# A change to a kernel

A Trainium2 kernel in raw Bass. Each change is traced through the code before it is run; then its result is given, and at the end why.

## The inputs

The reference program's inputs, by name, type and shape:

~~~text
x: float32 [16, 256, 2048]
ctx_4096: float32 [16, 256, 2048]
L0_xattn_Wq: float32 [512, 256]
L0_xattn_Wk: float32 [512, 256]
L0_xattn_Wv: float32 [512, 256]
L0_xattn_Wo: float32 [256, 512]
L0_xattn_bo: float32 [256]
L0_xattn_g: float32 [1, 256, 1]
L0_ffn_W_res: float32 [16, 2048]
L0_ffn_W_pre: float32 [4, 2048]
L0_ffn_W_post: float32 [4, 2048]
L0_ffn_H_res_base: float32 [4, 4]
L0_ffn_H_pre_base: float32 [4]
L0_ffn_H_post_base: float32 [4]
L0_ffn_gate: float32 [1]
L0_ffn_W_branch: float32 [512, 512]
~~~

## The kernel

This version passes the check below. Parts that the changes do not touch are left out, as marked.

~~~python
from contextlib import ExitStack
import concourse.bass as bass
from concourse import mybir
ALU = mybir.AluOpType
ACT = mybir.ActivationFunctionType
AX_X = mybir.AxisListType.X
F32 = mybir.dt.float32
F32R = mybir.dt.float32r
P = 128
BANK = 512
LN_EPS = 1e-5
NORM_FLOOR = 1e-12
STREAMS = 4
SINKHORN_ITERS = 50
SINKHORN_TAU = 0.1
# ... lines 16 to 22 stand in the diff
    def wait_ge(self, sem, value):
        if value > self.got.get(sem, 0):
            self.got[sem] = value
            self.engine.wait_ge(sem, value)
def xattn_ffn(nc, x, ctx, ctx_t, x_t, wq_t, wk_t, wv_t, wo_t, bo, g, w_maps_t, base, gate, w_branch, x2_spill, out):
    NB, C, N = x.shape
    HID = wq_t.shape[1]
    CT = C // P
    NT = N // P
    DT = HID // P
    HEADS = HID // DIM_HEAD
    NQ = N // BANK
    PER = NT // NQ
    COLS = N // STREAMS
    KT = COLS // P
    MAPS = w_maps_t.shape[1]
    RES = STREAMS * STREAMS
    TMAX = max(GROUPS) * CT
    FIRST = [sum(GROUPS[:n]) for n in range(len(GROUPS))]
    GROUP_OF = [n for n, size in enumerate(GROUPS) for _ in range(size)]
# ... lines 43 to 46 left out
    QB = 3
    def keys_of(b):
        return [(half, b, r, i) for r in range(DT) for half in "AB" for i in range(NQ)]
    def places_of(b):
        return keys_of(b) + [("Q", b, i) for i in range(STEPS)]
    order_of_places = [p for b in range(NB) for p in places_of(b)]
    place_ahead = dict(zip(order_of_places[1:], order_of_places))
    TAIL = ("T", NB)
    tasks = {}
    def put(place, *task):
        tasks.setdefault(place, []).append(task)
    for b in range(NB):
        keys = keys_of(b)
        if b:
            put(keys[0], "norm", b - 1)
            put(keys[3], "logits", b - 1)
        for i in range(NQ):
            put(keys[5 + i], "stat", b, i)
            put(keys[8 + 2 * i], "xmap", b, i)
        put(keys[9], "mean", b)
        put(keys[12], "center", b)
        put(keys[18], "wq", b)
        if b + 1 < NB:
            put(keys[16], "load", b + 1)
# ... lines 71 to 91 stand in the diff
    def use_tb(place, *name):
        TB[name] = len(TB)
        tb_at.setdefault(place, []).append(name)
        mine = SCALAR_READS if name[0] in ("fg", "pre", "y") else VECTOR_READS
# ... lines 96 to 104 stand in the diff
        if kind == "A":
            r, i = place[2:]
            if r >= 2 and i < 3:
                use_tb(place, "chain", b, r - 2, i)
            use_tb_behind(place)
            if r >= 1 and i >= 2:
                use_tb(place, "fg", b * FG + (r - 1) * NQ + i - 2)
        elif kind == "B":
            r, i = place[2:]
            if r >= 1 and i < 2:
                use_tb(place, "fg", b * FG + (r - 1) * NQ + i + 2)
            if r == DT - 1 and i >= 1:
                use_tb(place, "fg", b * FG + r * NQ + i - 1)
            use_tb_behind(place)
        else:
            i = place[2]
            if i < 3:
                use_tb(place, "chain", b, DT - 2, i)
            if 2 <= i < 5:
                use_tb(place, "chain", b, DT - 1, i - 2)
            if i == 0:
                use_tb(place, "fg", b * FG + DT * NQ - 1)
            if 4 <= i < NT + 4:
                use_tb(place, "fg", b * FG + DT * NQ + i - 4)
            use_tb_behind(place)
    use_tb_behind(TAIL)
    tb_names = list(TB)
    stack = ExitStack()
    with stack:
        def sb(name, shape, dt=F32):
            return stack.enter_context(nc.sbuf_tensor(name, shape, dt))
        def sem(name):
            return stack.enter_context(nc.semaphore(name))
        s_const = sem("s_const")
# ... lines 139 to 146 stand in the diff
        s_ctx = [sem(f"s_ctx{i}") for i in range(NQ)]
        s_ctxt = [sem(f"s_ctxt{i}") for i in range(NQ)]
        s_xt = [sem(f"s_xt{i}") for i in range(NQ)]
        s_xm = sem("s_xm")
        s_kl = sem("s_kl")
        s_kmax = sem("s_kmax")
        s_kneg = sem("s_kneg")
        s_kexp = sem("s_kexp")
        s_ksum = sem("s_ksum")
        s_tb = sem("s_tb")
        s_tba = sem("s_tba")
        s_tbv = sem("s_tbv")
        s_use = sem("s_use")
        s_kcr = sem("s_kcr")
        s_ql = sem("s_ql")
        s_qmax = sem("s_qmax")
        s_qsub = sem("s_qsub")
# ... lines 164 to 184 left out
        s_xpa = sem("s_xpa")
        s_xp = sem("s_xp")
        s_ma = sem("s_ma")
        s_md = sem("s_md")
# ... lines 189 to 191 left out
        wb = sb("wb", [P, KT, COLS])
# ... lines 193 to 196 left out
        ident = sb("ident", [P, P])
        head_mask = sb("head_mask", [P, P])
        bo_heads = sb("bo_heads", [P, C])
        base_rows = sb("base_rows", [P, MAPS])
        gcol = sb("gcol", [P, CT])
        gates = sb("gates", [P, 4])
        x_sb = [sb(f"x_sb{i}", [P, CT, N]) for i in range(2)]
        x_tr = sb("x_tr", [P, NT, C])
        ctx_sb = [sb(f"ctx_sb{i}", [P, CT, N]) for i in range(2)]
        ctxt = sb("ctxt", [P, NT, C])
        k_exp = sb("k_exp", [P, N])
        turned = [sb(f"turned{i}", [P, BANK]) for i in range(3)]
        chain_raw = sb("chain_raw", [P, C])
        chain_t = sb("chain_t", [P, C])
        chain_m = sb("chain_m", [P, P])
        merged = sb("merged", [P, DT, C])
        q_sb = [sb(f"q_sb{i}", [P, 2, HID]) for i in range(QB)]
# ... lines 214 to 221 stand in the diff
        mv1 = sb("mv1", [P, CT, 2])
        mv2 = sb("mv2", [P, CT, 2])
        r1 = sb("r1", [P, CT])
        neg_m1 = sb("neg_m1", [P, CT])
        var1 = sb("var1", [P, CT])
        var2 = sb("var2", [P, 2, CT])
        half_power = sb("half_power", [P, CT])
        neg_m2 = sb("neg_m2", [P, CT])
        rr = sb("rr", [P, CT])
        qmax = sb("qmax", [P, 2, HEADS])
        qhalf = sb("qhalf", [P, 2 * HEADS, DIM_HEAD // 2])
        qsum = sb("qsum", [P, 2, 2, 2 * HEADS])
        kmax = sb("kmax", [P, 1 + NQ])
        ksum = sb("ksum", [P, NQ + 2])
        nrm = sb("nrm", [P, 2, 3, 2])
        raw = sb("raw", [P, CT, MAPS])
        lg = sb("lg", [P, 2 * TMAX, MAPS])
        r2_all = sb("r2_all", [P, NB * CT])
# ... lines 240 to 247 stand in the diff
        tb = [stack.enter_context(nc.psum_tensor(f"tb{i}", [P, BANK], F32)) for i in range(2)]
        kc_bank = stack.enter_context(nc.psum_tensor("kc_bank", [P, BANK], F32))
        misc = stack.enter_context(nc.psum_tensor("misc", [P, BANK], F32))
        x_maps = [misc[:, ct * MAPS:(ct + 1) * MAPS] for ct in range(CT)]
        on_maps = [misc[:, (CT + ct) * MAPS:(CT + ct + 1) * MAPS] for ct in range(CT)]
        def kl_count(b, dt, i):
            return (b * DT + dt) * NQ + i + 1
        def slot(b):
            return GROUP_OF[b] % 2 * TMAX + (b - FIRST[GROUP_OF[b]]) * CT
        def tile_in_group(tile):
            return tile - FIRST[GROUP_OF[tile // CT]] * CT
        def quarter(i):
            return slice(i * BANK, (i + 1) * BANK)
        def quarter_tiles(i):
            return slice(i * PER, (i + 1) * PER)
        def wait_read(w, n):
            name = tb_names[n]
# ... lines 265 to 268 left out
        def sync_program(e):
            w = Passed(e)
            small = [
                (bo_heads[:], bo.rearrange("(a c) -> a c", a=1).broadcast_to([P, C])),
                (base_rows[:], base.rearrange("(a m) -> a m", a=1).broadcast_to([P, MAPS])),
                (gcol[:], g),
                (gates[:, 0:1], gate.rearrange("(a c) -> a c", a=1).broadcast_to([P, 1])),
# ... lines 276 to 299 left out
            def load_x(b, i):
                if b:
                    w.wait_ge(s_x[i], b * 16)
                if b >= 2:
                    w.wait_ge(s_spill[i], (b - 1) * 16)
                    w.wait_ge(s_rst, (b - 2) * NQ + i + 1)
                nc.sync.dma_start(x_sb[b % 2][:, :, quarter(i)],
                                  x[b].rearrange("(t p) n -> p t n", p=P)[:, :, quarter(i)]).then_inc(s_x[i], 16)
            def spill(b, i):
                w.wait_ge(s_res, (b * PAIRS + 2 * i + 2) * CT)
                nc.sync.dma_start(x2_spill[b].rearrange("(t p) n -> p t n", p=P)[:, :, quarter(i)],
                                  x_sb[b % 2][:, :, quarter(i)]).then_inc(s_spill[i], 16)
            def behind(place):
                for task in tasks.get(place, ()):
                    if task[0] == "load":
                        for i in range(NQ):
                            load_x(task[1], i)
                            load_x_t(task[1], i)
                            load_ctx(task[1], i)
# ... lines 319 to 334 stand in the diff
                    load_ctx(0, 0)
                d, s = small[i]
                nc.sync.dma_start(d, s).then_inc(s_small[i], 16)
                if i == first:
                    for p in range(1, NQ):
                        load_ctx(0, p)
            for p in range(NQ):
                load_ctxt(0, p)
                load_x(0, p)
                load_x_t(0, p)
            for b in range(NB):
                for place in keys_of(b):
                    behind(place)
                for i in range(STEPS):
                    if b + 1 < NB and 4 <= i < 4 + NQ:
                        load_ctxt(b + 1, i - 4)
                    if i >= 12 and (i - 12) % 4 == 0:
# ... lines 352 to 359 stand in the diff
            w = Passed(e)
            def take_tb(*name):
                n = TB[name]
                if n >= 2:
                    wait_read(w, n - 2)
                return tb[n % 2]
            def key_logits(b, dt, i):
                if dt:
                    w.wait_ge(s_kexp, kl_count(b, dt - 1, i))
                else:
                    w.wait_ge(s_small[7], 16)
                    w.wait_ge(s_ctx[i], (b + 1) * 16)
                    if b and i < 2:
                        w.wait_ge(s_qsub, (b - 1) * NT + NT - 1 + i)
                    elif b:
                        w.wait_ge(s_scl, ((b - 1) * PAIRS + PAIRS - 3 + i) * 2)
                for ct in range(CT):
# ... lines 377 to 379 left out
            def key_transpose(b, dt, i):
# ... lines 381 to 384 left out
                for j in range(PER):
                    at = (i * PER + j) * P
                    t = nc.tensor.transpose(bank[:, j * P:(j + 1) * P], k_exp[:, at:at + P], ident[:])
                t.then_inc(s_tb, 1)
            def key_context(b, dt, i):
# ... lines 390 to 392 left out
                elif i == 0 and b:
# ... lines 394 to 402 left out
            def chain(b, dt, k):
# ... lines 404 to 409 left out
                elif k == 1:
# ... lines 411 to 455 left out
            def return_pair(b, p):
# ... lines 457 to 462 left out
                for ct in range(CT):
                    for j in range(2):
                        at = ct * 2 * P + j * P
                        nc.tensor.transpose(kc_bank[:, at:at + P], on[j][:, ct * P:(ct + 1) * P], ident[:])
                for j in range(2):
                    for ct in range(CT):
                        t = nc.tensor.matmul(on_maps[ct], on[j][:, ct * P:(ct + 1) * P], wmap[:, 2 * p + j, :], start=False,
                                             stop=p == PAIRS - 1 and j == 1 and ct == CT - 1)
                t.then_inc(s_ret, 1)
            def maps_of_x(b, q):
                w.wait_ge(s_xt[q], (b + 1) * 16)
                if q == 0:
                    w.wait_ge(s_small[4], 16)
                    w.wait_ge(s_lg, b)
                    w.wait_ge(s_ready, 6)
                for j in range(PER):
                    for ct in range(CT):
                        t = nc.tensor.matmul(x_maps[ct], x_tr[:, q * PER + j, ct * P:(ct + 1) * P], wmap[:, q * PER + j, :],
                                             start=q == 0 and j == 0 and ct == 0, stop=False)
                t.then_inc(s_xm, 1)
            def behind(place):
# ... lines 484 to 497 stand in the diff
                        w.wait_ge(s_tba, SCALAR_READS["pre", tile])
                        for k in range(KT):
                            t = nc.tensor.matmul(bank[:], pre_t[:, k * P:(k + 1) * P], wb[:, k, :], start=k == 0,
                                                 stop=k == KT - 1)
                        t.then_inc(s_tb, 1)
            w.wait_ge(s_const, 6)
            w.wait_ge(s_small[4], 16)
            for nt in range(NT):
                t = nc.tensor.matmul(misc[:, 0:MAPS], chain_t[:, 0:P], wmap[:, nt, :], start=nt == 0, stop=nt == NT - 1)
            t.then_inc(s_wsum, 1)
            for b in range(NB):
                for r in range(DT):
                    for i in range(NQ):
                        if r or not b:
                            key_logits(b, r, i)
                        if r >= 2 and i < 3:
# ... lines 514 to 526 left out
                for i in range(STEPS):
# ... lines 528 to 543 left out
                    if b + 1 < NB and i in (16, 17, 21, 23):
                        key_logits(b + 1, 0, (16, 17, 21, 23).index(i))
# ... lines 546 to 548 left out
            behind(TAIL)
        def vector_program(e):
            w = Passed(e)
            w.wait_ge(s_small[0], 16)
            nc.vector.tensor_scalar(bo_heads[:], bo_heads[:], 1.0 / HEADS, None, ALU.mult).then_inc(s_ready, 1)
            w.wait_ge(s_small[2], 16)
            nc.vector.tensor_scalar(gcol[:], gcol[:], float(C) ** 0.5, None, ALU.mult).then_inc(s_ready, 1)
            w.wait_ge(s_sig, 1)
            nc.vector.tensor_scalar(gates[:, 1:2], gates[:, 1:2], 1.0, None, ALU.add).then_inc(s_ready, 1)
# ... lines 558 to 560 left out
            nc.vector.tensor_scalar(gates[:, 3:4], gates[:, 2:3], -1.0, 1.0, ALU.mult, ALU.add).then_inc(s_ready, 1)
# ... lines 562 to 569 left out
            def chain_bank(b, dt, k):
# ... lines 571 to 576 left out
                elif k == 1:
                    w.wait_ge(s_const, 5)
                    nc.vector.tensor_tensor(chain_m[:], bank[:, 0:P], head_mask[:], ALU.mult).then_inc(s_tbv, 1)
                else:
                    if b:
                        w.wait_ge(s_use, b * FG)
                    nc.vector.tensor_tensor(merged[:, dt, :], bank[:, 0:C], bo_heads[:], ALU.add).then_inc(s_tbv, 1)
# ... lines 584 to 592 left out
            def key_sum(b, dt):
                n = b * DT + dt
                w.wait_ge(s_kexp, kl_count(b, dt, NQ - 1))
                nc.vector.tensor_reduce(ksum[:, NQ:NQ + 1], ksum[:, 0:NQ], AX_X, ALU.add).then_inc(s_ksum, 1)
                w.wait_ge(s_ksum, 2 * n + 1)
                nc.vector.reciprocal(ksum[:, NQ + 1:NQ + 2], ksum[:, NQ:NQ + 1]).then_inc(s_ksum, 1)
            def context_out(b, dt):
# ... lines 600 to 604 left out
                nc.vector.tensor_scalar(chain_raw[:], kc_bank[:, 0:C], ksum[:, NQ + 1:NQ + 2], None,
                                        ALU.mult).then_inc(s_kcr, 1)
            def quarter_stats(target, b, i):
                for ct in range(CT):
                    t = nc.vector.bn_stats(target[:, ct, i, :], x_sb[b % 2][:, ct, quarter(i)])
                return t
            def row_stats(target, source):
                for ct in range(CT):
                    t = nc.vector.bn_aggr(target[:, ct, :], source[:, ct, :, :].rearrange("p a b -> p (a b)"))
# ... lines 614 to 617 left out
            def first_mean(b):
# ... lines 619 to 625 left out
                nc.vector.tensor_scalar(neg_m1[:], mv1[:, :, 0], -1.0, None, ALU.mult).then_inc(s_st, 1)
                nc.vector.tensor_scalar(var1[:], mv1[:, :, 1], LN_EPS, None, ALU.add).then_inc(s_st, 1)
            def norm_rows(b):
# ... lines 629 to 635 left out
                nc.vector.tensor_scalar(var2[:, 0, :], mv2[:, :, 1], LN_EPS, None, ALU.add).then_inc(s_n2, 1)
                nc.vector.tensor_scalar(var2[:, 1, :], mv2[:, :, 1], 1.0 + RMS_EPS, RMS_EPS * LN_EPS, ALU.mult,
                                        ALU.add).then_inc(s_n2, 1)
                nc.vector.tensor_tensor(neg_m2[:], neg_m1[:], mv2[:, :, 0], ALU.subtract).then_inc(s_n2, 1)
                nc.vector.tensor_scalar(m1_all[:, rows], neg_m1[:], -1.0, None, ALU.mult).then_inc(s_n2, 1)
                w.wait_ge(s_r2, 2 * b + 1)
                nc.vector.scalar_tensor_tensor(out=nmur_all[:, rows], in0=mv2[:, :, 0], scalar=-1.0, in1=r2_all[:, rows],
                                               op0=ALU.mult, op1=ALU.mult).then_inc(s_n2, 1)
            def logits(b):
# ... lines 645 to 652 left out
                for ct in range(CT):
                    t = nc.vector.scalar_tensor_tensor(out=raw[:, ct, :], in0=on_maps[ct], scalar=gcol[:, ct:ct + 1],
                                                       in1=raw[:, ct, :], op0=ALU.mult, op1=ALU.add)
                t.then_inc(s_lgs, 1)
                w.wait_ge(s_lgs, 3 * b + 2)
                for ct in range(CT):
                    t = nc.vector.scalar_tensor_tensor(out=raw[:, ct, :], in0=wsum[:], scalar=neg_m2[:, ct:ct + 1],
                                                       in1=raw[:, ct, :], op0=ALU.mult, op1=ALU.add)
                t.then_inc(s_lgs, 1)
                w.wait_ge(s_lgs, 3 * b + 3)
                for ct in range(CT):
                    t = nc.vector.scalar_tensor_tensor(out=lg[:, slot(b) + ct, :], in0=raw[:, ct, :], scalar=rr[:, ct:ct + 1],
                                                       in1=base_rows[:], op0=ALU.mult, op1=ALU.add)
# ... lines 666 to 671 left out
            def query_subtract(b, i):
# ... lines 673 to 675 left out
                if p >= QB:
                    last = (p - QB) * 2 + 1
                    w.wait_ge(s_tb, TB["fg", last // NT * FG + DT * NQ + last % NT] + 1)
                nc.vector.tensor_tensor(q_sb[p % QB][:, i % 2, :].rearrange(heads, d=DIM_HEAD),
                                        big[i % 2].rearrange(heads, d=DIM_HEAD),
                                        qmax[:, i % 2, :].unsqueeze(2).broadcast_to([P, HEADS, DIM_HEAD]),
                                        ALU.subtract).then_inc(s_qsub, 1)
            def query_sum(b, p):
                n = b * PAIRS + p
                w.wait_ge(s_half, n + 1)
                nc.vector.tensor_reduce(qsum[:, p % 2, 0, :], qhalf[:], AX_X, ALU.add).then_inc(s_qsum, 1)
# ... lines 687 to 697 left out
            def residual_pair(b, p):
# ... lines 699 to 702 left out
                for ct in range(CT):
                    nc.vector.scalar_tensor_tensor(
                        out=x_sb[b % 2][:, ct, cols], in0=kc_bank[:, ct * 2 * P:(ct + 1) * 2 * P], scalar=gcol[:, ct:ct + 1],
                        in1=x_sb[b % 2][:, ct, cols], op0=ALU.mult, op1=ALU.add).then_inc(s_res, 1)
                if p % 2:
                    w.wait_ge(s_res, (n + 1) * 2)
                    if b:
                        w.wait_ge(s_n2, 6 * b - 5)
                    quarter_stats(stats2, b, p // 2).then_inc(s_rst, 1)
            skd = [0]
            def step(instruction):
                instruction.then_inc(s_skd, 1)
                skd[0] += 1
                w.wait_ge(s_skd, skd[0])
            def sinkhorn(gr):
                T = GROUPS[gr] * CT
                first = FIRST[gr]
# ... lines 720 to 728 stand in the diff
                    return v.unsqueeze(3).broadcast_to([P, T, STREAMS, STREAMS])
                def by_column(m):
                    return m.rearrange("p t i j -> p t j i")
# ... lines 732 to 740 stand in the diff
                step(nc.vector.tensor_tensor(skp, skz, over_i(skr), ALU.subtract))
                yield
                w.wait_ge(s_ska, acts + 1)
                step(nc.vector.tensor_reduce(ska, skp, AX_X, ALU.add))
                yield
                w.wait_ge(s_ska, acts + 2)
                step(nc.vector.scalar_tensor_tensor(out=sku, in0=ska, scalar=-1.0, in1=skr, op0=ALU.mult,
                                                    op1=ALU.subtract))
                step(nc.vector.tensor_tensor(skw, skz, over_i(sku), ALU.add))
                step(nc.vector.tensor_reduce(skr, by_column(skw), AX_X, ALU.max))
                step(nc.vector.tensor_tensor(skp, skw, over_j(skr), ALU.subtract))
                yield
                w.wait_ge(s_ska, acts + 3)
                step(nc.vector.tensor_reduce(ska, by_column(skp), AX_X, ALU.add))
                yield
                w.wait_ge(s_ska, acts + 4)
                step(nc.vector.scalar_tensor_tensor(out=skv, in0=ska, scalar=-1.0, in1=skr, op0=ALU.mult,
                                                    op1=ALU.subtract))
                step(nc.vector.tensor_tensor(skw, skz, over_i(sku), ALU.add))
                step(nc.vector.tensor_tensor(skw, skw, over_j(skv), ALU.add))
# ... lines 761 to 763 left out
                while done < SINKHORN_ITERS:
                    w.wait_ge(s_ska, acts)
                    rounds = min(REFRESH, SINKHORN_ITERS - done)
                    for r in range(rounds):
                        if r:
                            step(nc.vector.tensor_tensor(skw, skp, over_j(skb), ALU.mult))
                        step(nc.vector.tensor_reduce(skr, skw if r else skp, AX_X, ALU.add))
                        step(nc.vector.reciprocal(ska, skr))
                        yield
                        step(nc.vector.tensor_tensor(skw, skp, over_i(ska), ALU.mult))
                        step(nc.vector.tensor_reduce(skr, by_column(skw), AX_X, ALU.add))
                        step(nc.vector.reciprocal(skb, skr))
                        yield
                    done += rounds
                    w.wait_ge(s_ska, acts + 1)
                    step(nc.vector.tensor_tensor(sku, sku, skr, ALU.add))
                    yield
                    w.wait_ge(s_ska, acts + 2)
                    step(nc.vector.tensor_tensor(skv, skv, skr, ALU.add))
                    step(nc.vector.tensor_tensor(skw, skz, over_i(sku), ALU.add))
                    step(nc.vector.tensor_tensor(skw, skw, over_j(skv), ALU.add))
                    yield
                    acts += 3
# ... lines 787 to 801 stand in the diff
                    yield
                    w.wait_ge(s_ska, acts + 1 + k)
                    step(nc.vector.tensor_reduce(soft[:, :, 0], target, AX_X, ALU.add))
                    step(nc.vector.reciprocal(soft[:, :, 1], soft[:, :, 0]))
                    step(nc.vector.tensor_tensor(target, target, over_streams(soft[:, :, 1]), ALU.mult))
                    if k == 0:
                        step(nc.vector.tensor_tensor(target, target, over_streams(r2_all[:, tiles]), ALU.mult))
                    yield
            running = {}
            def add_stream(tile, i, j):
                t = tile_in_group(tile)
# ... lines 813 to 844 stand in the diff
                        norm_rows(task[1])
                    elif task[0] == "logits":
                        logits(task[1])
                    elif task[0] == "stat":
                        first_stats(*task[1:])
                    elif task[0] == "mean":
                        first_mean(task[1])
                    elif task[0] == "sink":
                        gr = task[1]
                        if gr not in running:
                            running[gr] = sinkhorn(gr)
                        next(running[gr], None)
                    elif task[0] == "mix":
                        mix(*task[1:])
            for b in range(NB):
                for r in range(DT):
                    for i in range(NQ):
# ... lines 862 to 876 left out
                for i in range(STEPS):
# ... lines 878 to 891 left out
                    if b + 1 < NB and i in (17, 18, 22, 24):
                        key_max(b + 1, 0, (17, 18, 22, 24).index(i))
                    behind(place)
                if b + 1 < NB:
                    key_max_all(b + 1, 0)
            read_banks(order_of_places[-1])
            behind(TAIL)
        SK_ACTS = 5 + 3 * -(-(SINKHORN_ITERS - 1) // REFRESH) + 2
        def scalar_program(e):
            w = Passed(e)
            def key_exp(b, dt, i):
# ... lines 903 to 907 left out
                nc.scalar.activation(k_exp[:, i * BANK:(i + 1) * BANK], big[i], ACT.Exp, bias=kmax[:, 0:1],
# ... lines 909 to 930 left out
            def scale_pair(b, p):
# ... lines 932 to 935 left out
                    w.wait_ge(s_ret, n)
                for j in range(2):
                    nc.scalar.activation(on[j][:], big[2 + k][:, j * C:(j + 1) * C], ACT.Copy,
                                         scale=nrm[:, k, 2, j:j + 1]).then_inc(s_scl, 1)
            def pre_out(tile):
                n = TB["pre", tile]
                w.wait_ge(s_tb, n + 1)
                if tile:
                    w.wait_ge(s_tb, TB["y", tile - 1] + 1)
                nc.scalar.copy(pre_t[:], tb[n % 2][:]).then_inc(s_tba, 1)
            def y_out(tile):
                n = TB["y", tile]
                w.wait_ge(s_tb, n + 1)
                nc.scalar.copy(y_sb[:], tb[n % 2][:]).then_inc(s_tba, 1)
            SK_STEPS = 3 + 1 + 4 + 1 + 3 + sum(
                6 * min(REFRESH, SINKHORN_ITERS - d) - 1 + 4 for d in range(1, SINKHORN_ITERS, REFRESH)) + 7 + 11
# ... lines 952 to 958 stand in the diff
                d = gr * SK_STEPS + 3
                function(skp, skp, ACT.Exp, d)
                yield
                d += 1
                function(ska, ska, ACT.Ln, d)
                yield
                d += 4
                function(skp, skp, ACT.Exp, d)
                yield
                d += 1
                function(ska, ska, ACT.Ln, d)
                yield
                d += 3
                function(skp, skw, ACT.Exp, d)
                yield
                done = 1
                while done < SINKHORN_ITERS:
# ... lines 976 to 980 left out
                    function(skr, ska, ACT.Ln, d)
                    yield
                    d += 1
                    function(skr, skb, ACT.Ln, d)
                    yield
                    d += 3
                    function(skp, skw, ACT.Exp, d)
                    yield
                yield
                d += 9
                function(pre, pre, ACT.Exp, d)
                yield
                yield
                d += 6
                function(post, post, ACT.Exp, d)
                yield
                yield
            running = {}
            def steps_through(tile):
# ... lines 1000 to 1031 stand in the diff
                        gr = task[1]
                        if gr not in running:
                            running[gr] = sinkhorn(gr)
                        next(running[gr], None)
                    elif task[0] == "mix":
                        mix(*task[1:])
            w.wait_ge(s_small[3], 16)
            nc.scalar.activation(gates[:, 1:2], gates[:, 0:1], ACT.Exp, scale=-1.0).then_inc(s_sig, 1)
            for b in range(NB):
                for r in range(DT):
                    for i in range(NQ):
                        behind(("A", b, r, i))
                        if r and i >= 2:
                            turn(b * FG + (r - 1) * NQ + i - 2)
                    for i in range(NQ):
                        key_exp(b, r, i)
                        if r and i < 2:
# ... lines 1049 to 1064 left out
            behind(TAIL)
        def pool_program(e):
# ... lines 1067 to 1080 left out
            def center(b):
                w.wait_ge(s_st, 7 * b + 6)
                for ct in range(CT):
                    rows = x_sb[b % 2][:, ct, :]
                    nc.gpsimd.tensor_scalar(rows, rows, neg_m1[:, ct:ct + 1], None, ALU.add).then_inc(s_cent, 1)
            def scale_wq(b):
# ... lines 1087 to 1090 left out
                for ct in range(CT):
                    nc.gpsimd.tensor_scalar(wqs[:, ct, :], wq[:, ct, :], r1[:, ct:ct + 1], None, ALU.mult).then_inc(s_wq, 1)
            def query_half(b, p):
# ... lines 1094 to 1098 left out
                nc.gpsimd.tensor_tensor(qhalf[:], exps[:, :, 0:DIM_HEAD // 2], exps[:, :, DIM_HEAD // 2:DIM_HEAD],
                                        ALU.add).then_inc(s_half, 1)
            def query_normalise(b, p):
# ... lines 1102 to 1105 left out
                nc.gpsimd.tensor_tensor(exps, exps,
                                        qsum[:, p % 2, 1, :].unsqueeze(2).broadcast_to([P, 2 * HEADS, DIM_HEAD]),
                                        ALU.mult).then_inc(s_qn, 1)
# ... lines 1109 to 1115 left out
            def behind(place):
                for task in tasks.get(place, ()):
                    b = task[1]
                    if task[0] == "norm":
                        w.wait_ge(s_n2, 6 * b + 3)
                        nc.gpsimd.tensor_tensor(r2_all[:, b * CT:(b + 1) * CT], var2[:, 0, :], half_power[:],
# ... lines 1122 to 1125 left out
                    elif task[0] == "mean":
                        w.wait_ge(s_st, 7 * b + 7)
                        nc.gpsimd.tensor_tensor(r1[:], var1[:], half_power[:], ALU.pow).then_inc(s_r1, 1)
                    elif task[0] == "center":
                        center(b)
                    elif task[0] == "wq":
                        scale_wq(b)
            for b in range(NB):
                for place in keys_of(b):
# ... lines 1135 to 1143 left out
            behind(TAIL)
# ... lines 1145 to 1161 left out
def kernel(x, ctx_4096, L0_xattn_Wq, L0_xattn_Wk, L0_xattn_Wv, L0_xattn_Wo, L0_xattn_bo, L0_xattn_g, L0_ffn_W_res,
# ... lines 1163 to 1185 left out
    for name, a in host.items():
# ... lines 1187 to 1195 left out
~~~

## The check

Each version is built for the chip and then run in the instruction-level simulator with its race detector on. The run must end, and the outputs must be finite and agree with the reference within bounds. A version can fail by a data race, a semaphore race, a deadlock, NaN or inf, wrong values, a read of memory that it has not written, or a refusal by the build. The simulator fills memory that was never written with NaN and refuses most reads of bytes that still belong to an earlier tile. The race detector takes semaphore waits and drains, with what follows from them, as order. Queue order serves between TensorE's matmuls and transposes, except in the row-tile case below; on another engine it does not order a compute instruction's write after an earlier compute instruction's read, whatever the distance. It also counts as data races, when nothing orders them, two engines on one PSUM bank and 32-partition quadrant, reads included; two matmuls from different row tiles of one tiling mode into one bank and quadrant; and two Pool instructions in which different Q7 cores both read or both write the same 16 partitions, the cores being counted from each operand's start partition. A wait on an engine's compute instruction covers its earlier compute instructions. Most reads of SBUF or PSUM bytes last written under another tensor's name are refused, padding included.

## Change 1, to the kernel above

~~~diff
--- before.py
+++ after.py
@@ -16,7 +16,7 @@
 RMS_EPS = 1.1920929e-07
 DIM_HEAD = 64
 REFRESH = 10
-GROUPS = (4, 4, 4, 2, 2)
+GROUPS = (4, 4, 4, 3, 1)
 class Passed:
     def __init__(self, engine):
         self.engine, self.got = engine, {}
@@ -71,21 +71,28 @@
     put(TAIL, "norm", NB - 1)
     put(TAIL, "logits", NB - 1)
     SINK = 5 + 2 * (SINKHORN_ITERS - 1) + 2 * 5 + 5
-    MIX = 12
-    for gr, size in enumerate(GROUPS):
-        sink = [("sink", gr)] * SINK
-        mix = [("mix", FIRST[gr] * CT + t, ph) for t in range(size * CT) for ph in range(MIX)]
-        if gr + 1 < len(GROUPS):
-            window = [p for b in range(FIRST[gr + 1], FIRST[gr + 1] + GROUPS[gr + 1]) for p in places_of(b)][4:]
-            if gr + 2 < len(GROUPS):
-                window += places_of(FIRST[gr + 2])[:4]
-        else:
-            window = [TAIL] * (len(sink) + len(mix))
-        early = min(len(window) - len(mix), len(window) * len(sink) // (len(sink) + len(mix)))
-        for n, task in enumerate(sink):
-            put(window[n * early // len(sink)], *task)
-        for n, task in enumerate(mix):
-            put(window[early + n * (len(window) - early) // len(mix)], *task)
+    MIX = 24
+    OUT_AT = (7, 11, 15, 19)
+    def spread(items, window):
+        for n, task in enumerate(items):
+            put(window[n * len(window) // len(items)], *task)
+    starts = [order_of_places.index(keys_of(FIRST[gr] + GROUPS[gr])[4]) if gr + 1 < len(GROUPS) else len(order_of_places)
+              for gr in range(len(GROUPS))]
+    ends = [starts[gr] + (starts[gr + 1] - starts[gr]) * 3 // 5 for gr in range(len(GROUPS) - 1)]
+    mixes = [[("mix", FIRST[gr] * CT + t, ph) for t in range(size * CT) for ph in range(MIX)]
+             for gr, size in enumerate(GROUPS)]
+    for gr in range(len(GROUPS) - 1):
+        spread([("sink", gr)] * SINK, order_of_places[starts[gr]:ends[gr]])
+    ready, waiting, owed = list(zip(ends, mixes)), [], 0
+    for at in range(ends[0], len(order_of_places)):
+        while ready and ready[0][0] <= at:
+            waiting += ready.pop(0)[1]
+        owed = min(owed + 6, 10)
+        while waiting and owed >= 5:
+            put(order_of_places[at], *waiting.pop(0))
+            owed -= 5
+    for task in waiting + [("sink", len(GROUPS) - 1)] * SINK + mixes[-1]:
+        put(TAIL, *task)
     TB = {}
     tb_at = {}
     SCALAR_READS, VECTOR_READS = {}, {}
@@ -96,9 +103,9 @@
         mine[name] = len(mine) + 1
     def use_tb_behind(place):
         for task in tasks.get(place, ()):
-            if task[0] == "mix" and task[2] == 3:
+            if task[0] == "mix" and task[2] == 6:
                 use_tb(place, "pre", task[1])
-            elif task[0] == "mix" and task[2] == 5:
+            elif task[0] == "mix" and task[2] == 8:
                 use_tb(place, "y", task[1])
     for place in order_of_places:
         kind, b = place[0], place[1]
@@ -139,8 +146,8 @@
         s_small = [sem(f"s_small{i}") for i in range(10)]
         s_x = [sem(f"s_x{i}") for i in range(NQ)]
         s_spill = [sem(f"s_spill{i}") for i in range(NQ)]
-        s_mixld = sem("s_mixld")
-        s_out = [sem(f"s_out{i}") for i in range(2)]
+        s_mixld = [sem(f"s_mixld{i}") for i in range(2)]
+        s_out = [sem(f"s_out{i}") for i in range(STREAMS)]
         s_ready = sem("s_ready")
         s_sig = sem("s_sig")
         s_wsum = sem("s_wsum")
@@ -214,8 +221,8 @@
         on = [sb(f"on{i}", [P, C]) for i in range(2)]
         y_sb = sb("y_sb", [P, COLS])
         pre_t = sb("pre_t", [P, COLS])
-        mix_ld = sb("mix_ld", [P, N])
-        mix_out = [sb(f"mix_out{i}", [P, COLS]) for i in range(2)]
+        mix_ld = [sb(f"mix_ld{i}", [P, N]) for i in range(2)]
+        mix_out = [sb(f"mix_out{i}", [P, COLS]) for i in range(STREAMS)]
         squares = sb("squares", [P, C], mybir.dt.bfloat16)
         stats1 = sb("stats1", [P, CT, NQ, 6])
         stats2 = sb("stats2", [P, CT, NQ, 6])
@@ -240,8 +247,11 @@
         nmur_all = sb("nmur_all", [P, NB * CT])
         m1_all = sb("m1_all", [P, NB * CT])
         skz_all, skp_all, skw_all = (sb(n, [P, TMAX, STREAMS, STREAMS]) for n in ("skz", "skp", "skw"))
-        sku_all, skv_all, ska_all, skb_all, skr_all, pre_all, post_all, bias_all = (
-            sb(n, [P, TMAX, STREAMS]) for n in ("sku", "skv", "ska", "skb", "skr", "pre", "post", "bias"))
+        sku_all, skv_all, ska_all, skb_all, skr_all = (
+            sb(n, [P, TMAX, STREAMS]) for n in ("sku", "skv", "ska", "skb", "skr"))
+        mix_all = [sb(f"mix{i}", [P, TMAX, STREAMS, STREAMS]) for i in range(2)]
+        pre_all, post_all, bias_all = ([sb(f"{n}{i}", [P, TMAX, STREAMS]) for i in range(2)]
+                                       for n in ("pre", "post", "bias"))
         soft_all = sb("soft", [P, TMAX, 2])
         big_t = stack.enter_context(nc.psum_tensor("big", [P, 4, BANK], F32))
         big = [big_t[:, i, :] for i in range(4)]
@@ -319,16 +329,22 @@
                     elif task[0] == "mix":
                         tile, ph = task[1:]
                         b, ct = tile // CT, tile % CT
-                        if ph == 0:
-                            for i in range(NQ):
-                                w.wait_ge(s_spill[i], (b + 1) * 16)
-                            w.wait_ge(s_md, tile * 16)
-                            nc.sync.dma_start(mix_ld[:], x2_spill[b, ct * P:(ct + 1) * P, :]).then_inc(s_mixld, 16)
-                        if ph >= 8:
-                            i = ph - 8
-                            w.wait_ge(s_md, tile * 16 + 4 * i + 4)
-                            nc.sync.dma_start(out[b, ct * P:(ct + 1) * P, i * COLS:(i + 1) * COLS],
-                                              mix_out[i % 2][:]).then_inc(s_out[i % 2], 16)
+                        if ph == 0 and tile == FIRST[GROUP_OF[b]] * CT:
+                            load_mix(tile)
+                        if ph == 12 and tile + 1 < NB * CT and GROUP_OF[(tile + 1) // CT] == GROUP_OF[b]:
+                            load_mix(tile + 1)
+                        for i in range(STREAMS):
+                            if ph == OUT_AT[i] + 4:
+                                w.wait_ge(s_md, tile * 16 + 4 * i + 4)
+                                nc.sync.dma_start(out[b, ct * P:(ct + 1) * P, i * COLS:(i + 1) * COLS],
+                                                  mix_out[i][:]).then_inc(s_out[i], 16)
+            def load_mix(tile):
+                b, ct = tile // CT, tile % CT
+                for i in range(NQ):
+                    w.wait_ge(s_spill[i], (b + 1) * 16)
+                if tile >= 2:
+                    w.wait_ge(s_md, (tile - 1) * 16)
+                nc.sync.dma_start(mix_ld[tile % 2][:], x2_spill[b, ct * P:(ct + 1) * P, :]).then_inc(s_mixld[tile % 2], 16)
             first = 7
             for i in [first, *[k for k in range(len(small)) if k != first]]:
                 if i == first:
@@ -352,8 +368,8 @@
                         spill(b, (i - 12) // 4)
                     behind(("Q", b, i))
             behind(TAIL)
-            for i in range(2):
-                w.wait_ge(s_out[i], NB * CT * 2 * 16)
+            for i in range(STREAMS):
+                w.wait_ge(s_out[i], NB * CT * 16)
             for i in range(NQ):
                 w.wait_ge(s_spill[i], NB * 16)
         def tensor_program(e):
@@ -484,14 +500,14 @@
                 for task in tasks.get(place, ()):
                     if task[0] == "xmap":
                         maps_of_x(*task[1:])
-                    elif task[0] == "mix" and task[2] == 3:
+                    elif task[0] == "mix" and task[2] == 6:
                         tile = task[1]
                         bank = take_tb("pre", tile)
                         w.wait_ge(s_xp, (tile + 1) * 3)
                         for j in range(KT):
                             t = nc.tensor.transpose(bank[:, j * P:(j + 1) * P], y_sb[:, j * P:(j + 1) * P], ident[:])
                         t.then_inc(s_tb, 1)
-                    elif task[0] == "mix" and task[2] == 5:
+                    elif task[0] == "mix" and task[2] == 8:
                         tile = task[1]
                         bank = take_tb("y", tile)
                         w.wait_ge(s_small[9], 16)
@@ -720,9 +736,9 @@
                 logit = slice(slot(first), slot(first) + T)
                 tiles = slice(first * CT, first * CT + T)
                 acts = gr * SK_ACTS
-                skz, skp, skw, sku, skv, ska, skb, skr, bias, soft = (
-                    a[:, 0:T] for a in (skz_all, skp_all, skw_all, sku_all, skv_all, ska_all, skb_all, skr_all, bias_all,
-                                        soft_all))
+                skz, skp, skw, sku, skv, ska, skb, skr, mixed, bias, soft = (
+                    a[:, 0:T] for a in (skz_all, skp_all, skw_all, sku_all, skv_all, ska_all, skb_all, skr_all,
+                                        mix_all[gr % 2], bias_all[gr % 2], soft_all))
                 def over_j(v):
                     return v.unsqueeze(2).broadcast_to([P, T, STREAMS, STREAMS])
                 def over_i(v):
@@ -732,9 +748,6 @@
                 def over_streams(v):
                     return v.unsqueeze(2).broadcast_to([P, T, STREAMS])
                 w.wait_ge(s_lg, first + GROUPS[gr])
-                if gr:
-                    w.wait_ge(s_ma, first * CT * STREAMS)
-                    w.wait_ge(s_xpa, first * CT)
                 step(nc.vector.tensor_scalar(skz.rearrange("p t i j -> p t (i j)"), lg[:, logit, 0:RES],
                                              1.0 / SINKHORN_TAU, None, ALU.mult))
                 step(nc.vector.tensor_reduce(skr, skz, AX_X, ALU.max))
@@ -787,15 +800,19 @@
                 w.wait_ge(s_ska, acts)
                 flat = skp.rearrange("p t i j -> p t (i j)")
                 diagonal = flat[:, :, 0:RES:STREAMS + 1]
+                mixed = mixed.rearrange("p t i j -> p t (i j)")
                 step(nc.vector.tensor_scalar(flat, flat, gates[:, 2:3], None, ALU.mult))
                 step(nc.vector.tensor_scalar(diagonal, diagonal, gates[:, 3:4], None, ALU.add))
                 step(nc.vector.tensor_reduce(skr, skp, AX_X, ALU.add))
-                step(nc.vector.tensor_tensor(flat, flat, r2_all[:, tiles].unsqueeze(2).broadcast_to([P, T, RES]), ALU.mult))
-                step(nc.vector.tensor_scalar(diagonal, diagonal, 1.0, None, ALU.add))
+                if gr >= 2:
+                    w.wait_ge(s_md, FIRST[gr - 1] * CT * 16)
+                step(nc.vector.tensor_tensor(mixed, flat, r2_all[:, tiles].unsqueeze(2).broadcast_to([P, T, RES]), ALU.mult))
+                kept = mixed[:, :, 0:RES:STREAMS + 1]
+                step(nc.vector.tensor_scalar(kept, kept, 1.0, None, ALU.add))
                 step(nc.vector.tensor_tensor(skr, skr, over_streams(nmur_all[:, tiles]), ALU.mult))
                 step(nc.vector.tensor_tensor(bias, skr, over_streams(m1_all[:, tiles]), ALU.add))
                 yield
-                for k, target in enumerate((pre_all[:, 0:T], post_all[:, 0:T])):
+                for k, target in enumerate((pre_all[gr % 2][:, 0:T], post_all[gr % 2][:, 0:T])):
                     cols = slice(RES + k * STREAMS, RES + (k + 1) * STREAMS)
                     step(nc.vector.tensor_reduce(soft[:, :, 0], lg[:, logit, cols], AX_X, ALU.max))
                     step(nc.vector.tensor_tensor(target, lg[:, logit, cols], over_streams(soft[:, :, 0]), ALU.subtract))
@@ -813,32 +830,31 @@
                 w.wait_ge(s_ma, tile * STREAMS + i + 1)
                 w.wait_ge(s_md, tile * 16 + 4 * i + j - 1)
                 nc.vector.scalar_tensor_tensor(
-                    out=mix_out[i % 2][:], in0=mix_ld[:, j * COLS:(j + 1) * COLS], scalar=skp_all[:, t, i, j:j + 1],
-                    in1=mix_out[i % 2][:], op0=ALU.mult, op1=ALU.add).then_inc(s_md, 1)
+                    out=mix_out[i][:], in0=mix_ld[tile % 2][:, j * COLS:(j + 1) * COLS],
+                    scalar=mix_all[GROUP_OF[tile // CT] % 2][:, t, i, j:j + 1], in1=mix_out[i][:],
+                    op0=ALU.mult, op1=ALU.add).then_inc(s_md, 1)
             def add_y(tile, i):
                 t = tile_in_group(tile)
                 w.wait_ge(s_tba, SCALAR_READS["y", tile])
                 w.wait_ge(s_md, tile * 16 + 4 * i + 3)
                 nc.vector.scalar_tensor_tensor(
-                    out=mix_out[i % 2][:], in0=y_sb[:], scalar=post_all[:, t, i:i + 1], in1=mix_out[i % 2][:],
+                    out=mix_out[i][:], in0=y_sb[:], scalar=post_all[GROUP_OF[tile // CT] % 2][:, t, i:i + 1], in1=mix_out[i][:],
                     op0=ALU.mult, op1=ALU.add).then_inc(s_md, 1)
             def mix(tile, ph):
                 t = tile_in_group(tile)
-                if ph == 2:
-                    for j in range(1, STREAMS):
-                        w.wait_ge(s_xpa, tile + 1)
-                        w.wait_ge(s_xp, tile * 3 + j - 1)
-                        nc.vector.scalar_tensor_tensor(
-                            out=y_sb[:], in0=mix_ld[:, j * COLS:(j + 1) * COLS], scalar=pre_all[:, t, j:j + 1], in1=y_sb[:],
-                            op0=ALU.mult, op1=ALU.add).then_inc(s_xp, 1)
-                elif 5 <= ph <= 7:
-                    add_stream(tile, 0, ph - 4)
-                elif ph == 8:
-                    add_y(tile, 0)
-                elif ph >= 9:
-                    for j in range(1, STREAMS):
-                        add_stream(tile, ph - 8, j)
-                    add_y(tile, ph - 8)
+                if 3 <= ph <= 5:
+                    j = ph - 2
+                    w.wait_ge(s_xpa, tile + 1)
+                    w.wait_ge(s_xp, tile * 3 + j - 1)
+                    nc.vector.scalar_tensor_tensor(
+                        out=y_sb[:], in0=mix_ld[tile % 2][:, j * COLS:(j + 1) * COLS],
+                        scalar=pre_all[GROUP_OF[tile // CT] % 2][:, t, j:j + 1], in1=y_sb[:],
+                        op0=ALU.mult, op1=ALU.add).then_inc(s_xp, 1)
+                for i in range(STREAMS):
+                    if OUT_AT[i] < ph < OUT_AT[i] + 4:
+                        add_stream(tile, i, ph - OUT_AT[i])
+                    elif ph == OUT_AT[i] + 4:
+                        add_y(tile, i)
             def behind(place):
                 for task in tasks.get(place, ()):
                     if task[0] == "norm":
@@ -952,7 +968,7 @@
             def sinkhorn(gr):
                 T = GROUPS[gr] * CT
                 skp, skw, ska, skb, skr, pre, post = (
-                    a[:, 0:T] for a in (skp_all, skw_all, ska_all, skb_all, skr_all, pre_all, post_all))
+                    a[:, 0:T] for a in (skp_all, skw_all, ska_all, skb_all, skr_all, pre_all[gr % 2], post_all[gr % 2]))
                 def function(target, source, func, count):
                     w.wait_ge(s_skd, count)
                     nc.scalar.activation(target, source, func).then_inc(s_ska, 1)
@@ -1000,32 +1016,30 @@
                 return (GROUP_OF[tile // CT] + 1) * SK_STEPS
             def start_output(tile, i):
                 t = tile_in_group(tile)
-                stored = tile * 2 + i // 2
-                if stored:
-                    w.wait_ge(s_out[i % 2], stored * 16)
-                w.wait_ge(s_mixld, (tile + 1) * 16)
+                group = GROUP_OF[tile // CT] % 2
+                if tile:
+                    w.wait_ge(s_out[i], tile * 16)
+                w.wait_ge(s_mixld[tile % 2], (tile // 2 + 1) * 16)
                 w.wait_ge(s_skd, steps_through(tile))
-                nc.scalar.activation(mix_out[i % 2][:], mix_ld[:, 0:COLS], ACT.Identity, bias=bias_all[:, t, i:i + 1],
-                                     scale=skp_all[:, t, i, 0:1]).then_inc(s_ma, 1)
+                nc.scalar.activation(mix_out[i][:], mix_ld[tile % 2][:, 0:COLS], ACT.Identity,
+                                     bias=bias_all[group][:, t, i:i + 1],
+                                     scale=mix_all[group][:, t, i, 0:1]).then_inc(s_ma, 1)
             def mix(tile, ph):
                 t = tile_in_group(tile)
                 if ph == 2:
-                    w.wait_ge(s_mixld, (tile + 1) * 16)
+                    w.wait_ge(s_mixld[tile % 2], (tile // 2 + 1) * 16)
                     w.wait_ge(s_skd, steps_through(tile))
                     if tile:
                         w.wait_ge(s_md, tile * 16)
-                    nc.scalar.activation(y_sb[:], mix_ld[:, 0:COLS], ACT.Identity, bias=nmur_all[:, tile:tile + 1],
-                                         scale=pre_all[:, t, 0:1]).then_inc(s_xpa, 1)
-                elif ph == 3:
+                    nc.scalar.activation(y_sb[:], mix_ld[tile % 2][:, 0:COLS], ACT.Identity, bias=nmur_all[:, tile:tile + 1],
+                                         scale=pre_all[GROUP_OF[tile // CT] % 2][:, t, 0:1]).then_inc(s_xpa, 1)
+                elif ph == 6:
                     pre_out(tile)
-                elif ph == 4:
-                    start_output(tile, 0)
-                elif ph == 5:
+                elif ph == 8:
                     y_out(tile)
-                elif ph == 7:
-                    start_output(tile, 1)
-                elif ph in (9, 10):
-                    start_output(tile, ph - 7)
+                for i in range(STREAMS):
+                    if ph == OUT_AT[i]:
+                        start_output(tile, i)
             def behind(place):
                 for task in tasks.get(place, ()):
                     if task[0] == "sink":
~~~

### Trace

1. Hunks in order.
- `GROUPS` becomes (4,4,4,3,1).
- The scheduler is rewritten: `MIX = 24`, `OUT_AT`, `starts`, `ends`, and a credit loop.
- TB phases move from 3/5 to 6/8.
- `s_mixld` becomes two semaphores, `s_out` four.
- `mix_ld` gets two buffers, `mix_out` four.
- `mix_all` is new; `pre/post/bias` are doubled by group parity.
- Sync: `load_mix`, stores at `OUT_AT[i]+4`, final waits. TensorE: phases only.
- Vector sinkhorn: two waits removed, an `s_md` wait added, the result goes to `mixed`. Vector and ScalarE mix phases are renumbered.

2. Sizes. The old groups sum to 16, so NB=16; the new ones also sum to 16. `kc_bank[:, ct*2*P...]` fills one bank with CT=2. `tb` holding COLS gives COLS=512, N=2048, NQ=4, NT=16, KT=4. TMAX stays 8. Growth: `mix_ld` 8 KiB, `mix_out` 4 KiB, `mix` 1 KiB, the doubled three 384 bytes, near 13.4 KiB. Visible tensors with plausible weights come to about 199 KiB, against the roughly 208 KiB the Trainium skill (SBUF) calls usable. Lines 189-191 and 193-196 are left out, so the total is not exact, but the margin exceeds 5 KiB.

3. Is each sinkhorn run after its logits? `starts[gr]` is `keys_of(FIRST+size)[4]`. For gr=3, that is batch 15, key 4; `logits(14)` sits at `keys_of(15)[3]`, and the wait is `s_lg >= 12+3`. For gr=4 all goes to TAIL, behind the earlier `put(TAIL, "logits", 15)`. Slots: group 3 uses 8..13, group 4 uses 0..1, within 16. `lg` of parity 0 is rewritten by group 4 only in TAIL, after sinkhorn 2 ended at `ends[2]`; each `step` waits on its own read. Closed.

4. The added wait in Vector's sinkhorn is on a semaphore Vector itself increments: `if gr >= 2: w.wait_ge(s_md, FIRST[gr - 1] * CT * 16)`. Could its increments come later in Vector's own queue? STEPS is left out; at least NT+4 = 20 steps exist, since `fg` uses run while `i < NT + 4`, so a batch has at least 52 places. Take 52. A full group is 208 places. Group 0 mixes number 192; credit gives 1.2 per place, so 160 places from `ends[0]` = starts[0]+124, finishing at about starts[1]+76. Sinkhorn 2 starts at starts[2], so its 128 is already issued. Group 1 mixes end at about starts[2]+76; starts[3] is 156 places after starts[2], so sinkhorn 3's value 256 is behind it. Group 2 mixes start at starts[2]+93 and need 160 places; starts[3] brings only 48 more, so the rest falls into `waiting`, which TAIL receives before sink 4. Sinkhorn 4 wants FIRST[3]*2*16 = 384, groups 0 to 2, all queued earlier. A larger STEPS only widens this. No self-deadlock.

5. Removed waits: `s_ma` and `s_xpa` guarded `skp_all`, `pre_all` and `bias_all` against ScalarE readers. Mixes now read `mix_all[g%2]`, `pre_all[g%2]`, `post_all[g%2]` and `bias_all[g%2]`. `skp` is read outside sinkhorn by nobody. For group gr the first write to a doubled buffer is `mixed`, behind the `s_md` wait; `bias`, `pre` and `post` follow. The last `s_md` of a tile follows its `s_ma`, `s_xpa`, `s_xp` and `s_tba` waits, so it covers all readers of group gr-2. ScalarE's Exp on `pre` waits `s_skd` after that. For gr 0 and 1 no earlier reader exists. Closed.

6. Step counts: the block had seven steps before the yield (flat, diagonal, reduce, r2, diagonal+1, skr, bias); it still has seven (flat, diagonal, reduce, mixed, kept, skr, bias). `d += 9` and `+ 7 + 11` hold. `mixed` is wholly written for 0:T before `kept` reads it, so there is no NaN. All are SBUF operands in f32 on legal engines.

7. `mix_ld`. Tile 0: load at phase 0, `s_mixld[0]` 16, waited `(0//2+1)*16`. Tile 1 loads at tile 0's phase 12, no `s_md` wait. Tile 2 loads at tile 1's phase 12 with `s_md >= 16`: tile 0 done, including its wait on `s_mixld[0]`, so two loads never fill one count. Middle tile 8 opens group 1 at phase 0 with `s_md >= 112`. Tile 31: `s_md >= 480`, `s_mixld[1]` expects 256, and 16 odd tiles supply it. Every tile is loaded once, and the guard stops at a group edge.

8. `s_spill` for b=14 is waited at 240 in TAIL while the spill of 15 may also be in flight. Does the change expose a new semaphore race? Before, tile 28 was already in the TAIL group and had that same wait at the same point after both spills, so this access is not altered. For earlier batches `load_x(b+1)` waits for spill b-1 on sync before spill b is issued, which orders increments.

9. Outputs. OUT_AT 7,11,15,19: ScalarE starts output 0 at phase 7, Vector adds at 8,9,10 and y at 11, where ScalarE also starts output 1. The last y is at 23, within MIX. Vector's `s_md` values run tile*16+1..16 in order. `start_output` waits `s_out[i] >= tile*16`, one store per tile per semaphore; the final wait of 512 matches 32 stores. `y_sb`: phase 2 waits `s_md >= tile*16`; `y_out` follows TensorE's transposes through `s_tb`.

10. TB order and cross-engine order. Credit caps at 10, so at most two mix tasks share a key or Q place; pre (6) and y (8) never do. Could TensorE's pre wait on a Vector bank read of the next place, while Vector already waits on it? Vector's mix tasks first depend on pre at phase 8 through `s_ma`, since ScalarE's `start_output` is queued behind `pre_out`, at least one place later. Whether `read_banks` precedes `behind` everywhere is left out (862-876, 878-891); the last calls print it in that order. Sink items for group 3 sit at about four per place in batch 15; the old schedule put nearly two per place there, and sinks come before mixes in each list on every engine. No cycle is shown.

11. Weighing: the riskiest new access is the overwrite of parity buffers `mix/pre/post/bias` while ScalarE may still read group gr-2; `w.wait_ge(s_md, FIRST[gr - 1] * CT * 16)` closes it, and its values are issued beforehand. The prefetch into `mix_ld[tile % 2]` is closed by `s_md >= (tile - 1) * 16`. What remains is the unseen order inside places, and space. The forecast is a pass.

Verdict before the run: it passes the check (chance of passing: 82 in 100).

### Result

The version passed the check.

## Why change 1 passed

A near version deadlocked:

~~~text
DeadlockException: Deadlock detected!
simulate(): machine quiescent with 41 timeline(s) still parked — deadlock:
  core 0 I-18772: parked on SemWait { wait: SyncWait { sync_type: semaphore, id: 175, ant_name: Some("s_xpa"), wait_mode: sem_ge_imm, wait_value: Some(25), wait_reg: None }, receive_overhead_ns: 11 }
  core 0 I-23614: parked on SemWait { wait: SyncWait { sync_type: semaphore, id: 119, ant_name: Some("s_mixld0"), wait_mode: sem_ge_imm, wait_value: Some(208), wait_reg: None }, receive_overhead_ns: 4 }
[cut]
~~~

From that version to this one:

~~~diff
--- before.py
+++ after.py
@@ -84,10 +84,13 @@
     for gr in range(len(GROUPS) - 1):
         spread([("sink", gr)] * SINK, order_of_places[starts[gr]:ends[gr]])
-        last = ends[gr + 1] if gr + 2 < len(GROUPS) else len(order_of_places)
-        some = order_of_places[ends[gr]:last]
-        spread(mixes[gr][:len(some)], some)
-        for task in mixes[gr][len(some):]:
-            put(TAIL, *task)
-    for task in [("sink", len(GROUPS) - 1)] * SINK + mixes[-1]:
+    ready, waiting, owed = list(zip(ends, mixes)), [], 0
+    for at in range(ends[0], len(order_of_places)):
+        while ready and ready[0][0] <= at:
+            waiting += ready.pop(0)[1]
+        owed = min(owed + 6, 10)
+        while waiting and owed >= 5:
+            put(order_of_places[at], *waiting.pop(0))
+            owed -= 5
+    for task in waiting + [("sink", len(GROUPS) - 1)] * SINK + mixes[-1]:
         put(TAIL, *task)
     TB = {}
~~~

The mix waits on `s_md` and `s_mixld` count tiles in ascending order: `load_mix` waits `s_md` for `(tile - 1) * 16`, and ScalarE waits `s_mixld[tile % 2]` for `(tile // 2 + 1) * 16`. The task lists must therefore issue all tiles in that order. One FIFO keeps it: `waiting += ready.pop(0)[1]`, `waiting.pop(0)`, and the leftovers go to TAIL ahead of `mixes[-1]`.

The near version cut each group separately and put `mixes[gr][len(some):]` into TAIL. The printed phases reach step 24, so a batch has at least 57 places. At 57, group 1 gets 194 places for 192 tasks and fits. Group 2 gets 100, so 92 tasks go to TAIL, from tile 20 phase 4 on. Group 3 then opens with tile 24 before TAIL.

The message fits. `s_mixld0` at 208 is the 13th even load, tile 24, and `s_xpa` at 25 is Vector's wait for tile 24. Likely Sync is parked in `load_mix(24)` on `s_md` 368, which needs tile 22 finished, queued in TAIL behind these waits; the cut message does not show that pair. The rule comes from the code. The same cyclic waits would likely hang a chip; not run there.

The trace in hindsight. Step 4 came nearest to deciding it: it followed group 2's overflow and found "the rest falls into `waiting`, which TAIL receives before sink 4". It tested only Vector's added `s_md` wait, though, and never said that group 3's mixes must stay behind that rest, which is what broke the near version. Its 52 places per batch is a loose bound; the printed steps give at least 57.

Step 10 is false in "the old schedule put nearly two per place there", meaning batch 15. At 57 places, 118 old sink items covered 62 places starting at the fifth of batch 14, so only nine of those places lay in batch 15. Its "sinks come before mixes in each list" is false for TAIL, where `waiting`, the leftover mixes of groups 2 and 3, comes before the sink items of group 4, as step 4 itself says.

The pass settles that the tensors of step 2 fit and, for the simulator, the unseen order inside places of step 10, both resting on left-out lines.

To carry over. When tasks whose semaphore counts follow a global tile number are redistributed over places, check that the overflow of one group cannot be queued behind the next group's tasks on the waiting engines.
